# A change to a kernel

A Trainium2 kernel in raw Bass for eight cores. Each change is traced through the code before it is run; then its result is given, and at the end why.

## The inputs

The reference program's inputs, by name, type and shape, before any split over the cores:

~~~text
L0_attn_x: float32 [4, 2048, 2048]
L0_attn_g_norm: float32 [2048]
L0_attn_Wq: float32 [2048, 2048]
L0_attn_Wkv: float32 [2048, 256]
L0_attn_Wout: float32 [2048, 2048]
L0_attn_g_out: float32 [2048]
L0_ffn_w_gate: float32 [8192, 2048]
L0_ffn_w_up: float32 [8192, 2048]
L0_ffn_w_down: float32 [2048, 8192]
~~~

## The kernel

This version passes the check below. Parts that the changes do not touch are left out, as marked.

~~~python
import itertools
import numpy as np
import ml_dtypes
from contextlib import ExitStack
import concourse.bass as bass
import concourse.mybir as mybir
from concourse.bass_utils import run_bass_kernel_spmd
F32 = mybir.dt.float32
BF16 = mybir.dt.bfloat16
I32 = mybir.dt.int32
F8 = mybir.dt.float8e4
AF = mybir.ActivationFunctionType
ALU = mybir.AluOpType
AX = mybir.AxisListType
BF = ml_dtypes.bfloat16
EPS = 1e-5
D, S, SA, I = 2048, 1024, 2048, 8192
DC, H, TT, TA, AC = 16, 16, 8, 16, 64
NSL = 128
SL_A, SL_B, SL_C, SL_D = 32, 28, 64, 24
N1 = SL_A + SL_B + SL_C + SL_D
KD = N1 - NSL
ND = 64 - KD
OT = 29
NKEEP, NRING = 6, 3
VALUES_AT = ((), (), (0,), (1,), (2,), (3,), (4, 5), (6,), (7,), (8,), (9,), (10, 11), (12,), (13,), (14,), (15,))
NW, NG, QG = 8, 8, 8
NY = 9
NLATE = 8
GLATE = 6
NTER = 64 - NLATE
NRES = 24
GRES = NRES // 8
MAGIC = 12582912.0
C_FW = float(np.float32(1.0) / np.float32(np.sqrt(np.float32(I))))
class Seq:
    def __init__(self, sem):
        self.sem, self.n = sem, 0
    def at(self, inst):
        inst.then_inc(self.sem, 1)
        self.n += 1
        return self.n
def build_program():
    nc = bass.Bass("TRN2", target_bir_lowering=False)
    def din(name, shape, dt=F32):
        return nc.dram_tensor(name, list(shape), dt, kind="ExternalInput").ap()
# ... lines 47 to 52 left out
    WoutG = din("WoutG", [4, 128, 4, D])
    WgT = din("WgT", [AC, 128, D])
    WuT = din("WuT", [AC, 128, D])
    WdT = din("WdT", [AC, 128, D])
    IDN = din("IDN", [128, 128], BF16)
    IDN32 = din("IDN32", [128, 128], F32)
    H128 = din("H128", [128, 128], BF16)
    H64x2 = din("H64x2", [128, 128], BF16)
    OUT = nc.dram_tensor("OUT", [S, D], F32, kind="ExternalOutput").ap().rearrange(
        "(t p) d -> t p d", p=128)
    s_scr = nc.dram_tensor("s_scr", [S, D], F32).ap().rearrange("(t p) d -> t p d", p=128)
    z1_scr = nc.dram_tensor("z1_scr", [NW, AC, 128, 256], BF16).ap()
    z1_rd = z1_scr.rearrange("w a (z q) f -> w (a z) q f", z=2)
    wd_scr = nc.dram_tensor("wd_scr", [128, AC, D], F8).ap()
    es = ExitStack()
    with es:
        def sbt(nm, shp, dt, st=es):
            return st.enter_context(nc.sbuf_tensor(nm, shp, dt))
        def sbt_top(nm, shp, dt, st=es):
            return st.enter_context(nc.sbuf_tensor(nm, shp, dt, side="right"))
        def pst(nm, shp, dt, st=es):
            return st.enter_context(nc.psum_tensor(nm, shp, dt))
        def sem(nm):
            return es.enter_context(nc.semaphore(nm))
        def sems(nm, n):
            return [sem(f"{nm}{i}") for i in range(n)]
# ... lines 79 to 110 left out
        sid = sbt("sid", [128, 128], BF16, ph)
# ... lines 112 to 139 left out
        qn = sbt("qn", [128, 3, 512], BF16, pa)
# ... lines 141 to 156 left out
        ktp = pst("ktp", [128, 1024], BF16, pp)
        qp = [pst(f"qp{i}", [128, 512], F32, pp) for i in range(3)]
        qtp = pst("qtp", [128, 1024], BF16, pp)
# ... lines 160 to 218 left out
        var_rdy, std_rdy, nb_rdy, xab_rdy, xn_rdy = (sem("var_rdy"), sem("std_rdy"), sem("nb_rdy"),
                                                     sem("xab_rdy"), sem("xn_rdy"))
        xtr, xtr_ev, kv_mm, k_ev, v_ev, k_sq, k_tr, k_trev = (sem("xtr"), sem("xtr_ev"), sem("kv_mm"), sem("k_ev"),
                                                              sem("v_ev"), sem("k_sq"), sem("k_tr"), sem("k_trev"))
        k_std, k_sc = sem("k_std"), sem("k_sc")
        i_q, i_tr, i_trev, i_dg, i_bc, i_ai = (sem("i_q"), sem("i_tr"), sem("i_trev"), sem("i_dg"), sem("i_bc"),
                                               sem("i_ai"))
        q_mm, q_sq, q_ss, q_std, q_n, q_tr, q_trev = (sem("q_mm"), sem("q_sq"), sem("q_ss"), sem("q_std"),
                                                      sem("q_n"), sem("q_tr"), sem("q_trev"))
        s_mm, s_exp, a_use, av_mm, av_ev, o_tr, o_trev = (sem("s_mm"), sem("s_exp"), sem("a_use"), sem("av_mm"),
                                                          sem("av_ev"), sem("o_tr"), sem("o_trev"))
# ... lines 230 to 234 left out
        st_z1 = sems("st_z1", 2)
        ld_wk = sems("ld_wk", NKEEP)
        ld_wd, wd_abs, wd_sum, wd_bc, wd_thr = (sems("ld_wd", 3), sem("wd_abs"), sem("wd_sum"), sem("wd_bc"),
                                                sem("wd_thr"))
        wd_sgn, wd_q, st_wd = sem("wd_sgn"), sem("wd_q"), sems("st_wd", 2)
        ld_wd8, ld_z1 = sems("ld_wd8", NG), sems("ld_z1", 3)
        z2_mm, z2_ev, z_q, z_s2 = sem("z2_mm"), sem("z2_ev"), sem("z_q"), sem("z_s2")
        ld_wl, wl_sgn, wl_q = sems("ld_wl", 3), sem("wl_sgn"), sem("wl_q")
        zm_rdy, zm_mm, zs_rdy, zs_mm = sem("zm_rdy"), sem("zm_mm"), sem("zs_rdy"), sem("zs_mm")
        t_ev, d_use, d_mm, d_silu, d_mul, o_rdy = (sem("t_ev"), sem("d_use"), sem("d_mm"), sem("d_silu"),
                                                  sem("d_mul"), sem("o_rdy"))
        ld_sx, st_o = sems("ld_sx", 2), sems("st_o", 2)
        def end_stage(eng):
            eng.drain().then_inc(stage_end, 1)
        def begin_stage(eng, k):
            eng.wait_ge(stage_end, 5 * k)
        def wd_items(oc):
            if oc < OT:
                return range(ND * oc // OT, ND * (oc + 1) // OT)
            if OT < oc < 63:
                return range(ND + NTER * (oc - OT - 1) // (62 - OT), ND + NTER * (oc - OT) // (62 - OT))
            return range(0)
        sum_slabs = [*range(5, NRES), *range(28, ND), 24, 25, 26, 27, 0, 1, 2, 3, 4]
        ternary_slabs = [24, 25, 26, 27, *range(NRES), *range(28, 8 * GLATE), *range(8 * GLATE + NLATE, AC)]
        def ring_place(n):
            if n < ND - NKEEP:
                return n
            if ND <= n < ND + NRING:
                return n - NKEEP - NRING
            return n - NKEEP - NKEEP - NRING if n >= ND + NRING + NKEEP else -1
        def kept_place(n):
            return n - ND + NKEEP if n < ND else n - ND - NRING
        def wd_tile(n):
            return wdraw[:, ring_place(n) % 3, :] if ring_place(n) >= 0 else wdk[:, kept_place(n), :]
        def wait_wd(eng, n):
            if ring_place(n) >= 0:
                eng.wait_ge(ld_wd[ring_place(n) % 3], 16 * (ring_place(n) // 3 + 1))
            else:
                eng.wait_ge(ld_wk[kept_place(n)], 16)
        def stored_place(j):
            return j if j < 4 else j - NRES if j >= 4 + NRES else -1
        def slabs_a(i):
            return range(SL_A * i // TA, SL_A * (i + 1) // TA)
        def slabs_b(u):
            return range(SL_A + SL_B * u // 32, SL_A + SL_B * (u + 1) // 32)
        def slabs_c(h):
            k0 = SL_A + SL_B
            return range(k0 + SL_C * h // H, k0 + SL_C * (h + 1) // H)
        def slabs_d(t):
            k0 = SL_A + SL_B + SL_C
            return range(k0 + 6 + 3 * t, k0 + 9 + 3 * t) if 0 <= t < 6 else range(k0, k0 + 6) if t < 0 else range(0)
        def slab_of(k):
            if k >= N1 - 4:
                return (0, 1, 64, 65)[k % 4]
            return k + 2 if k < 62 else k + 4
        def on_act(k):
            return k < SL_A or k >= SL_A + SL_B + SL_C or (k < SL_A + SL_B and k % 2 == 0)
        act_count = list(itertools.accumulate(int(on_act(k)) for k in range(N1)))
        dve_count = [k + 1 - n for k, n in enumerate(act_count)]
        def slab_out(k):
            n = slab_of(k)
            return wabs[:, n:n + 1] if n < NSL else wdabs[:, n - NSL:n - NSL + 1]
        def wait_slab_used(eng, k):
            if on_act(k):
                eng.wait_ge(m_act, act_count[k])
            else:
                eng.wait_ge(m_dve, dve_count[k])
        def wait_slab(eng, k):
            eng.wait_ge(ld_ring[k % 4], 16 * (k // 4 + 1))
        def sync_prog(sync):
            def ldslab(k):
                if k >= 4:
                    wait_slab_used(sync, k - 4)
                sync.dma_start(out=wraw[:, k % 4, :], in_=(WgT, WuT, WdT)[slab_of(k) // 64][slab_of(k) % 64 if slab_of(k) < NSL else slab_of(k) - NSL + ND]).then_inc(ld_ring[k % 4], 16)
            def ldx(i):
                if i >= 3:
                    if i - 3 < TT:
                        sync.wait_ge(i_q, i - 2)
                    else:
                        sync.wait_ge(xab_rdy, i - 2)
                sync.dma_start(out=xt[:, i % 3, :], in_=x_own[i] if i < TT else x_oth[i - TT]
                               ).then_inc(ld_x[i % 3], 16)
            ldx(0)
            sync.dma_start(out=sid[:], in_=IDN).then_inc(ld_const, 16)
            sync.dma_start(out=sid32[:], in_=IDN32).then_inc(ld_const, 16)
            sync.dma_start(out=sh128[:], in_=H128).then_inc(ld_const, 16)
# ... lines 321 to 342 left out
                        ldslab(k + 3)
                sync.wait_ge(n_rdy, t + 1)
                sync.dma_start(out=s_scr[t], in_=sT[:, t % 2, :]).then_inc(st_s[t % 2], 16)
            end_stage(sync)
            begin_stage(sync, 1)
            def ldgu(oc):
                for mi, w in enumerate((WgT, WuT)):
                    sl = 2 * mi + oc % 2
                    sync.wait_ge(w_q, 2 * (oc - 2) + mi + 1)
                    sync.dma_start(out=wraw[:, sl, :], in_=w[oc]).then_inc(ld_ring[sl], 16)
            def ldwd(k):
                r = ring_place(k)
                if r < 0:
                    sync.dma_start(out=wdk[:, kept_place(k), :], in_=WdT[sum_slabs[k]]).then_inc(ld_wk[kept_place(k)], 16)
                    return
                if 0 <= r - 3 < ND - NKEEP - NRING:
                    sync.wait_ge(wd_abs, r - 2)
                elif r >= 3:
                    held = r - 3 - (ND - NKEEP - NRING)
                    sync.wait_ge(wd_q, (held if held < NRING else held + NKEEP) + 1)
                sync.dma_start(out=wdraw[:, r % 3, :], in_=WdT[sum_slabs[k] if k < ND else ternary_slabs[k - ND]]
                               ).then_inc(ld_wd[r % 3], 16)
            def stz1(oc):
                sync.wait_ge(z_lo, oc + 1)
                sync.dma_start(out=z1_scr[:, oc, :, :].rearrange("w i f -> i w f"),
                               in_=z1st[:, oc % 2, :, :, :].rearrange("p w h t -> p w (h t)")
                               ).then_inc(st_z1[oc % 2], 16)
            ldwd(0)
            ldwd(1)
            for oc in range(AC):
                if oc + 2 < AC:
                    ldgu(oc + 2)
                for k in wd_items(oc):
                    j = k - ND
                    if j >= 0 and stored_place(j) >= 0:
                        b = stored_place(j) % 2
                        sync.wait_ge(wd_q, j + 1)
                        sync.dma_start(out=wd_scr[:, ternary_slabs[j], :], in_=wd8s[:, b, :]).then_inc(st_wd[b], 16)
                    if k + 2 < ND:
                        ldwd(k + 2)
                    elif 1 <= j <= NRING:
                        ldwd(k + NKEEP + NRING - 1)
                    elif j > NKEEP + NRING and j + 2 < NTER:
                        ldwd(k + 2)
                if oc:
                    stz1(oc - 1)
            stz1(AC - 1)
            for b in range(2):
                sync.wait_ge(st_wd[b], 16 * (NTER - NRES) // 2)
                sync.wait_ge(st_z1[b], 16 * 32)
            end_stage(sync)
            begin_stage(sync, 2)
            def ldz1(m):
                if m >= 3:
                    sync.wait_ge(z2_mm, 2 * (m - 3) + 2)
                sync.dma_start(out=z1r[:, m % 3, :, :, :].rearrange("p q h t -> p q (h t)"),
                               in_=z1_rd[m // NG, :, (m % NG) * QG:(m % NG + 1) * QG, :]).then_inc(ld_z1[m % 3], 16)
            for m in range(NW * NG):
                ldz1(m)
                if NG - 1 <= m < NG - 1 + GLATE - GRES:
                    g = m - NG + 1 + GRES
                    sync.dma_start(out=wd8[:, (g - GRES) * QG:(g - GRES + 1) * QG, :],
                                   in_=wd_scr[:, g * QG:(g + 1) * QG, :]).then_inc(ld_wd8[g], 16)
        def gpsimd_prog(gpsimd):
            gpsimd.wait_ge(ld_x[0], 16)
            gpsimd.dma_start(out=wkv[:], in_=WkvG).then_inc(ld_wkv, 16)
            for g in range(4):
                if g < 2:
                    gpsimd.wait_ge(xab_rdy, 5 + 5 * g)
                else:
                    gpsimd.wait_ge(q_mm, 8 * (g - 1))
                gpsimd.dma_start(out=wq[:, g % 2, :, :], in_=WqG[g]).then_inc(ld_wq[g % 2], 16)
            gpsimd.wait_ge(q_mm, 32)
            gpsimd.wait_ge(q_trev, 32)
            gpsimd.dma_start(out=goB[:], in_=g_outB).then_inc(ld_go, 16)
            for g in range(4):
# ... lines 419 to 424 left out
            def ldsx(n):
                c = slice((n % 4) * 512, (n % 4 + 1) * 512)
                gpsimd.dma_start(out=sx[:, n % 2, 0, :], in_=s_scr[n // 4][:, c]).then_inc(ld_sx[n % 2], 16)
                gpsimd.dma_start(out=sx[:, n % 2, 1, :], in_=x_own[n // 4][:, c]).then_inc(ld_sx[n % 2], 16)
            gpsimd.wait_ge(ld_z1[2], 16)
            for i in range(NLATE):
                if i >= 3:
                    gpsimd.wait_ge(wl_q, i - 2)
                gpsimd.dma_start(out=wdr[:, i % 3, :], in_=WdT[8 * GLATE + i]).then_inc(ld_wl[i % 3], 16)
            gpsimd.wait_ge(wl_q, NLATE)
            gpsimd.dma_start(out=wd8e[:], in_=wd_scr[:, AC - QG:AC, :]).then_inc(ld_wd8[NG - 1], 16)
            for b in range(2):
                gpsimd.wait_ge(st_s[b], 16 * (TT // 2))
# ... lines 438 to 448 left out
        def tensor_prog(tensor):
            def mm(out, w, x, start, stop, skip=False):
                return tensor.matmul(out, w, x, start=start, stop=stop, skip_group_check=skip)
# ... lines 452 to 454 left out
            def k_transp(i):
                tensor.wait_ge(k_ev, i + 1)
                if i:
                    tensor.wait_ge(k_trev, i)
                tensor.transpose(ktp[:, 0:128], xab[:, i % 2, 0:128], sid[:]).then_inc(k_tr, 1)
            for i in range(TA):
                tensor.wait_ge(xab_rdy, i + 1)
                for g in range(2):
                    if 2 <= i <= TT + 1:
                        tensor.wait_ge(i_trev, 2 * (i - 2) + g + 1)
                    elif i:
                        tensor.wait_ge(xtr_ev, 2 * (i - 1) + g + 1)
                    for j in range(8):
                        c = g * 8 + j
                        t = tensor.transpose(tp[g][:, j * 128:(j + 1) * 128], xab[:, i % 2, c * 128:(c + 1) * 128],
                                             sid[:])
                    t.then_inc(xtr, 1)
                if i:
# ... lines 473 to 476 left out
                for c in range(DC):
                    lhs = xaT[:, c, i * 128:(i + 1) * 128] if i < TT else xoT[:, i % 2, c, :]
                    t = mm(kvp[:, 0:256], lhs, wkv[:, c, :], c == 0, c == DC - 1)
                t.then_inc(kv_mm, 1)
                if 1 <= i <= TT:
                    r = i - 1
                    tensor.wait_ge(i_q, r + 1)
                    for g in range(2):
                        for j in range(8):
                            c = g * 8 + j
                            t = tensor.transpose(tp[g][:, j * 128:(j + 1) * 128], qb[:, r % 2, c * 128:(c + 1) * 128],
                                                 sid[:])
                        t.then_inc(i_tr, 1)
                    tensor.wait_ge(i_dg, r + 1)
                    if r:
                        tensor.wait_ge(i_ai, r)
                    mm(qp[0][:, 0:128], ones32[:], dg[:], True, True).then_inc(i_bc, 1)
            k_transp(TA - 1)
            def q_transp(u):
                tensor.wait_ge(q_n, u + 1)
                if u:
                    tensor.wait_ge(q_trev, u)
                for j in range(4):
                    t = tensor.transpose(qtp[:, j * 128:(j + 1) * 128], qn[:, u % 3, j * 128:(j + 1) * 128], sid[:])
                t.then_inc(q_tr, 1)
            tensor.wait_ge(i_ai, TT)
            for u in range(32):
                hg, tt = u // 8, u % 8
                if tt == 0:
                    tensor.wait_ge(ld_wq[hg % 2], 16 * (hg // 2 + 1))
                if u >= 3:
                    tensor.wait_ge(q_n, u - 2)
                for c in range(DC):
                    t = mm(qp[u % 3][:, :], xaT[:, c, tt * 128:(tt + 1) * 128], wq[:, hg % 2, c, :],
                           c == 0, c == DC - 1)
                t.then_inc(q_mm, 1)
                if u >= 2:
                    q_transp(u - 2)
            q_transp(30)
            q_transp(31)
            def scores(n):
                h, kc = n // TA, n % TA
                if n >= 2:
                    tensor.wait_ge(s_exp, n - 1)
                for ns in range(2):
                    t = mm(psS[n % 2][:, ns * 512:(ns + 1) * 512], khT[:, kc * 128:(kc + 1) * 128],
                           qhT[:, h, ns * 512:(ns + 1) * 512], True, True)
                t.then_inc(s_mm, 1)
            def values(n):
                h, kc = n // TA, n % TA
                tensor.wait_ge(s_exp, n + 1)
                for b in range(3):
                    if kc == 0 and h:
                        tensor.wait_ge(av_ev, 3 * (h - 1) + b + 1)
                    for j in range(3 if b < 2 else 2):
                        q = 3 * b + j
                        t = mm(pav[b][:, j * 129:(j + 1) * 129], attnU[:, n % 8, q * 128:(q + 1) * 128],
                               vT1[:, kc, 0:129], kc == 0 and j == 0, kc == TA - 1, skip=True)
                    if kc == TA - 1:
                        t.then_inc(av_mm, 1)
                if kc < TA - 1:
                    t.then_inc(a_use, 1)
            def o_transp(h):
                tensor.wait_ge(av_ev, 3 * h + 3)
                if h:
                    tensor.wait_ge(o_trev, h)
                for q in range(TT):
                    t = tensor.transpose(pot[:, q * 128:(q + 1) * 128], oh[:, h % 2, q, :], sid[:])
                t.then_inc(o_tr, 1)
            tensor.wait_ge(k_trev, TA)
            tensor.wait_ge(q_trev, 32)
            scores(0)
            scores(1)
# ... lines 550 to 573 left out
            def chain(oc, mi):
                ps, done = ((pg, g_mm), (pu, u_mm))[mi]
                tensor.wait_ge(w_q, 2 * oc + mi + 1)
                if oc:
                    tensor.wait_ge((g_ev, y_rdy)[mi], oc)
                for c in range(DC):
                    for ns in range(2):
                        t = mm(ps[:, ns * 512:(ns + 1) * 512], wt[:, oc % 2, mi, c, :],
                               iaT[:, c, ns * 512:(ns + 1) * 512], c == 0, c == DC - 1)
                t.then_inc(done, 1)
            def hadamard(oc):
                tensor.wait_ge(y_lo, oc + 1)
                if oc:
                    tensor.wait_ge(z_lo, oc)
                for ns in range(2):
                    cols = slice(ns * 512, (ns + 1) * 512)
                    mm(pz[:, cols], sh128[:], yhi[:, oc % 2, cols], True, False)
                    t = mm(pz[:, cols], sh128[:], ylo[:, oc % 2, cols], False, True)
                t.then_inc(h_mm, 1)
            for oc in range(AC):
                chain(oc, 0)
                if oc > 0:
                    hadamard(oc - 1)
                if oc == OT:
                    tensor.wait_ge(wd_sum, 1)
                    mm(pm[:, 0:1], ones32[:], wsum[:, 2:3], True, True).then_inc(wd_bc, 1)
                chain(oc, 1)
            hadamard(AC - 1)
            end_stage(tensor)
            begin_stage(tensor, 2)
            def second(w, g):
                m = w * NG + g
                tensor.wait_ge(ld_z1[m % 3], 16 * (m // 3 + 1))
                for hb in range(2):
                    if m:
                        tensor.wait_ge(z2_ev, 2 * (m - 1) + hb + 1)
                    ps = pzw[hb][:, :].rearrange("p (q t) -> p q t", q=4)
                    mm(ps, sh64[:], z1r[:, m % 3, 4 * hb:4 * hb + 4, 0, :], True, False)
                    mm(ps, sh64[:], z1r[:, m % 3, 4 * hb:4 * hb + 4, 1, :], False, True).then_inc(z2_mm, 1)
            def max_to_tokens(w):
                tensor.wait_ge(zm_rdy, w + 1)
                mm(pq[w % 2][:, 0:128], zmx[:], sid32[:], True, True).then_inc(zm_mm, 1)
            def scale_to_rows(w):
                tensor.wait_ge(zs_rdy, w + 1)
                mm(pq[w % 2][:, 128:256], ones32[:], zmg[:], True, True).then_inc(zs_mm, 1)
            def down(w, g, half):
                if half == 0:
                    tensor.wait_ge(t_ev, w * NG + g + 1)
                    if w == 0 and GLATE <= g < NG - 1:
                        tensor.wait_ge(wl_q, 8 * (g - GLATE) + 8)
                    elif w == 0 and g >= GRES:
                        tensor.wait_ge(ld_wd8[g], 16)
                ks = range(4 * half, 4 * half + 4)
                by_bank = (g, half) in ((0, 0), (NG - 1, 1))
                for k, n in [(k, n) for n in range(4) for k in ks] if by_bank else [(k, n) for k in ks for n in range(4)]:
                    q = g * QG + k
                    wrow = wd8k[:, q, :] if q < NRES else wd8[:, q - NRES, :] if q < AC - QG else wd8e[:, q - AC + QG, :]
                    if q == 0 and w:
                        tensor.wait_ge(d_silu, 4 * (w - 1) + n + 1)
                    t = mm(pd[:, n * 512:(n + 1) * 512], y2T[:, (w * NG + g) % NY, k, :], wrow[:, n * 512:(n + 1) * 512],
                           q == 0, q == AC - 1)
                    if q == AC - 1:
                        t.then_inc(d_mm, 1)
                if half == 1 and g < NG - 1:
                    t.then_inc(d_use, 1)
            for g in range(NG):
                second(0, g)
            max_to_tokens(0)
            scale_to_rows(0)
            for w in range(NW):
                late = 6 if w == 0 else 0
                if w + 1 < NW and late == 0:
                    second(w + 1, 0)
                for s in range(2 * NG):
                    down(w, s // 2, s % 2)
                    if w + 1 < NW:
                        if 0 <= s + 1 - late < NG:
                            second(w + 1, s + 1 - late)
                        if s == (13 if w == 0 and late > 3 else 11 if w == 0 else 8):
                            max_to_tokens(w + 1)
                        if s == (14 if w == 0 and late > 3 else 12 if w == 0 else 9):
                            scale_to_rows(w + 1)
        def vector_prog(vector):
            vq = Seq(vsem)
            def after(n):
                vector.wait_ge(vsem, n)
            vector.memset(ones32[:], 1.0).then_inc(ones_rdy, 1)
            vector.memset(nmag[:], -MAGIC)
            vector.memset(epsB[:, 0:1], EPS)
            vector.memset(epsB[:, 1:2], EPS * EPS)
            vector.memset(epsB[:, 2:3], 1e-12 / 16.0)
            vector.memset(epsB[:, 3:4], 1e-12 / 4096.0).then_inc(ones_rdy, 1)
            vector.memset(vT1[:, :, 128:129], 1.0)
            vector.wait_ge(ld_const, 80)
            def moments(i):
                p = i % 2
                vector.wait_ge(ld_x[i % 3], 16 * (i // 3 + 1))
                for c in range(4):
                    n = vq.at(vector.bn_stats(stats6[:, p, c, :], xt[:, i % 3, c * 512:(c + 1) * 512]))
                after(n)
                if i >= 2:
                    vector.wait_ge(nb_rdy, i - 1)
                    vector.wait_ge(std_rdy, i - 1)
                vector.bn_aggr(stats2[:, p, :], stats6[:, p, :, :]).then_inc(var_rdy, 1)
            def rscales(i):
                p = i % 2
                vector.wait_ge(std_rdy, i + 1)
                if i >= 2:
                    vector.wait_ge(xab_rdy, i - 1)
                    vector.wait_ge(xn_rdy, min(i - 1, TT))
                after(vq.at(vector.reciprocal(rstd[:, p, :], sqv[:, p, :])))
                vector.tensor_scalar(nbias[:, p, :], rstd[:, p, :], stats2[:, p, 0:1], -1.0, ALU.mult, ALU.mult
                                     ).then_inc(nb_rdy, 1)
            def quantize(i):
                b = i % 2
                xs = xt[:, i % 3, :]
                vector.wait_ge(xn_rdy, i + 1)
                after(vq.at(vector.tensor_reduce(amaxv[:], xs, AX.X, ALU.max, apply_absolute_value=True)))
                after(vq.at(vector.tensor_scalar_max(amaxv[:], amaxv[:], EPS)))
                n = vq.at(vector.tensor_scalar_mul(ainv_all[:, i:i + 1], amaxv[:], 1.0 / 128.0))
# ... lines 694 to 703 left out
            def x_evict(i):
                for g in range(2):
                    dst = xaT[:, g * 8:g * 8 + 8, i * 128:(i + 1) * 128] if i < TT else xoT[:, i % 2, g * 8:g * 8 + 8, :]
                    vector.wait_ge(xtr, 2 * i + g + 1)
                    if i - 2 >= TT:
                        vector.wait_ge(kv_mm, i - 1)
                    vector.tensor_mul(dst, tp[g][:, :].rearrange("p (c t) -> p c t", c=8),
                                      gT[:, g * 8:g * 8 + 8].rearrange("p (c o) -> p c o", o=1).broadcast_to([128, 8, 128])
                                      ).then_inc(xtr_ev, 1)
            def kv_evict(i):
                vector.wait_ge(kv_mm, i + 1)
                vector.wait_ge(xtr, 2 * i + 2)
                vector.tensor_copy(xab[:, i % 2, 0:128], kvp[:, 0:128]).then_inc(k_ev, 1)
                vector.tensor_copy(vT1[:, i, 0:128], kvp[:, 128:256]).then_inc(v_ev, 1)
            def k_evict(i):
                vector.wait_ge(k_tr, i + 1)
                vector.tensor_copy(khT[:, i * 128:(i + 1) * 128], ktp[:, 0:128]).then_inc(k_trev, 1)
            def a_evict(i):
                vector.wait_ge(i_bc, i + 1)
                vector.tensor_copy(aivB[:, i * 128:(i + 1) * 128], qp[0][:, 0:128]).then_inc(i_ai, 1)
# ... lines 724 to 741 left out
            def slab_sum(k):
                wait_slab(vector, k)
                vector.tensor_reduce(slab_out(k), wraw[:, k % 4, :], AX.X, ALU.add, apply_absolute_value=True
                                     ).then_inc(m_dve, 1)
# ... lines 746 to 765 left out
            def o_evict(h):
                vector.wait_ge(o_tr, h + 1)
                vector.tensor_copy(qhT[:, h, :], pot[:, :]).then_inc(o_trev, 1)
# ... lines 769 to 813 left out
            vector.wait_ge(m_bc, 1)
            after(vq.at(vector.tensor_scalar(mB[:, 0:2], pwo[0][:, 0:2], 1.0 / (I * D), EPS, ALU.mult, ALU.max)))
            vector.tensor_scalar_mul(thrB[:, 0:2], mB[:, 0:2], 0.5)
            vector.wait_ge(i_ai, TT)
# ... lines 818 to 822 left out
            def tern(oc):
                for mi in range(2):
                    sl = 2 * mi + oc % 2
                    vector.wait_ge(w_sgn, 2 * oc + mi + 1)
                    if oc >= 2:
                        vector.wait_ge((g_mm, u_mm)[mi], oc - 1)
                    vector.scalar_tensor_tensor(wt[:, oc % 2, mi, :, :], wraw[:, sl, :], thrB[:, mi:mi + 1],
                                                wsg[:, mi, :], ALU.is_gt, ALU.min, saturate=False).then_inc(w_q, 1)
            def y_low(oc):
                vector.wait_ge(y_hi, oc + 1)
                if oc >= 2:
                    vector.wait_ge(h_mm, oc - 1)
                vector.tensor_sub(ylo[:, oc % 2, :], yv[:], yhi[:, oc % 2, :]).then_inc(y_lo, 1)
            def z_low(oc):
                vector.wait_ge(z_hi, oc + 1)
                if oc >= 2:
                    vector.wait_ge(st_z1[oc % 2], 16 * (oc // 2))
                pzw3 = pz[:, :].rearrange("p (w f) -> p w f", w=NW)
                vector.tensor_sub(z1st[:, oc % 2, :, 1, :], pzw3, z1st[:, oc % 2, :, 0, :]).then_inc(z_lo, 1)
            def ternary_down(items):
                for k in items:
                    if k >= ND:
                        j = k - ND
                        vector.wait_ge(wd_sgn, j + 1)
                        s = stored_place(j)
                        if s >= 2:
                            vector.wait_ge(st_wd[s % 2], 16 * (s // 2))
                        if 4 <= j <= NRING + NKEEP:
                            vector.wait_ge(wd_q, j)
                        vector.scalar_tensor_tensor(wd8s[:, s % 2, :] if s >= 0 else wd8k[:, ternary_slabs[j], :], wd_tile(k),
                                                    thrB[:, 2:3], wdsg[:, j % 2, :], ALU.is_gt, ALU.min, saturate=False
                                                    ).then_inc(wd_q, 1)
            tern(0)
            for oc in range(AC):
                b = oc % 2
                if oc:
                    y_low(oc - 1)
                if oc + 1 < AC:
                    tern(oc + 1)
                if oc == OT:
                    vector.wait_ge(wd_abs, ND)
                    vector.tensor_reduce(wsum[:, 2:3], wdabs[:], AX.X, ALU.add).then_inc(wd_sum, 1)
                vector.wait_ge(g_mm, oc + 1)
                if oc >= 2:
                    vector.wait_ge(g_silu, oc - 1)
                vector.tensor_mul(gs[:, b, :], pg[:, :], aivB[:]).then_inc(g_ev, 1)
                if oc == OT:
                    vector.wait_ge(wd_bc, 1)
                    after(vq.at(vector.tensor_scalar(mB[:, 2:3], pm[:, 0:1], 1.0 / (I * D), EPS, ALU.mult, ALU.max)))
                    vector.tensor_scalar_mul(md128[:], mB[:, 2:3], 1.0 / 128.0)
                    vector.tensor_scalar_mul(thrB[:, 2:3], mB[:, 2:3], 0.5).then_inc(wd_thr, 1)
# ... lines 874 to 881 left out
                ternary_down(wd_items(oc)[1:])
            y_low(AC - 1)
            z_low(AC - 1)
            end_stage(vector)
            begin_stage(vector, 2)
            def zmax(w, g):
                vector.wait_ge(z2_ev, 2 * (w * NG + g) + 2)
                rows = z2[:, g, :].rearrange("p (q t) -> p t q", q=QG)
                if g == 0:
                    vq.at(vector.tensor_reduce(zmx[:], rows, AX.X, ALU.max, apply_absolute_value=True))
                else:
                    after(vq.n)
                    after(vq.at(vector.tensor_reduce(zmg[:], rows, AX.X, ALU.max, apply_absolute_value=True)))
                    t = vector.tensor_max(zmx[:], zmx[:], zmg[:])
                    if g == NG - 1:
                        t.then_inc(zm_rdy, 1)
                    else:
                        vq.at(t)
            def scales(w):
                vector.wait_ge(zm_mm, w + 1)
                after(vq.at(vector.tensor_reduce(zm1[:], pq[w % 2][:, 0:128], AX.X, ALU.max)))
                after(vq.at(vector.tensor_mul(zm1[:], zm1[:], amu[:, w:w + 1])))
                after(vq.at(vector.tensor_scalar_max(zt2[:, w:w + 1], zm1[:], EPS)))
                after(vq.at(vector.reciprocal(zr[:], zt2[:, w:w + 1])))
                after(vq.at(vector.tensor_mul(zsc[:, w % 2:w % 2 + 1], zr[:], amu128[:, w:w + 1])))
                vector.tensor_scalar_mul(zmg[:], sid32[:], zsc[:, w % 2:w % 2 + 1]).then_inc(zs_rdy, 1)
                vector.tensor_mul(s2md[:, w:w + 1], zt2[:, w:w + 1], md128[:]).then_inc(z_s2, 1)
                vector.wait_ge(zs_mm, w + 1)
            def quant(w, g):
                rows = z2[:, g, :].rearrange("p (q t) -> p q t", q=QG)
                scale = pq[w % 2][:, 128:256].rearrange("p (o t) -> p o t", o=1).broadcast_to([128, QG, 128])
                after(vq.at(vector.tensor_mul(rows, rows, scale)))
                vector.tensor_scalar(z2[:, g, :], z2[:, g, :], 127.0, MAGIC, ALU.min, ALU.add).then_inc(z_q, 1)
            def residual(n):
                vector.wait_ge(d_silu, n + 1)
                vector.wait_ge(ld_sx[n % 2], 32 * (n // 2 + 1))
                vector.tensor_mul(sx[:, n % 2, 0, :], sx[:, n % 2, 0, :], sil[:, n % 3, :]).then_inc(d_mul, 1)
                vector.wait_ge(d_mul, n + 1)
                vector.tensor_add(sx[:, n % 2, 1, :], sx[:, n % 2, 1, :], sx[:, n % 2, 0, :]).then_inc(o_rdy, 1)
            def ternary_late(i):
                vector.wait_ge(wl_sgn, i + 1)
                vector.scalar_tensor_tensor(wd8[:, 8 * GLATE - NRES + i, :], wdr[:, i % 3, :], thrB[:, 2:3], wsl[:],
                                            ALU.is_gt, ALU.min, saturate=False).then_inc(wl_q, 1)
            zmax(0, 0)
            zmax(0, 1)
            zmax(0, 2)
            ternary_late(0)
            zmax(0, 3)
            zmax(0, 4)
            ternary_late(1)
            zmax(0, 5)
            zmax(0, 6)
            zmax(0, 7)
            scales(0)
            quant(0, 0)
            quant(0, 1)
            ternary_late(2)
            quant(0, 2)
            quant(0, 3)
            ternary_late(3)
            quant(0, 4)
            quant(0, 5)
            ternary_late(4)
            quant(0, 6)
            ternary_late(5)
            quant(0, 7)
            ternary_late(6)
            zmax(1, 0)
            ternary_late(7)
            zmax(1, 1)
            zmax(1, 2)
            zmax(1, 3)
            zmax(1, 4)
            zmax(1, 5)
            zmax(1, 6)
            zmax(1, 7)
            scales(1)
            for g in range(NG):
                quant(1, g)
                if g == 2:
                    residual(0)
                    residual(1)
            for w in range(1, NW + 1):
# ... lines 965 to 973 left out
                if w + 1 < NW:
# ... lines 975 to 977 left out
                    for g in range(NG):
                        quant(w + 1, g)
        def scalar_prog(scalar):
            def slab_sum(k, dump):
                wait_slab(scalar, k)
                if k:
                    scalar.wait_ge(m_act, act_count[k] - 1)
                scalar.activation(dump[:], wraw[:, k % 4, :], AF.Abs, accum_out=slab_out(k)).then_inc(m_act, 1)
            def deviation(i):
                p = i % 2
                scalar.wait_ge(var_rdy, i + 1)
                if i >= 2:
                    scalar.wait_ge(nb_rdy, i - 1)
                scalar.activation(sqv[:, p, 0:1], stats2[:, p, 1:2], AF.Sqrt, bias=epsB[:, 0:1])
                scalar.activation(sqv[:, p, 1:2], stats2[:, p, 1:2], AF.Sqrt, bias=epsB[:, 1:2], scale=1.0 + EPS
                                  ).then_inc(std_rdy, 1)
            def normalize(i):
                p, xs = i % 2, xt[:, i % 3, :]
                scalar.wait_ge(nb_rdy, i + 1)
                if i >= 2:
                    scalar.wait_ge(k_tr, i - 1)
                scalar.activation(xab[:, p, :], xs, AF.Identity, bias=nbias[:, p, 1:2], scale=rstd[:, p, 1:2]
                                  ).then_inc(xab_rdy, 1)
                if i < TT:
                    scalar.wait_ge(xab_rdy, i + 1)
                    scalar.activation(xs, xs, AF.Identity, bias=nbias[:, p, 0:1], scale=rstd[:, p, 0:1]
                                      ).then_inc(xn_rdy, 1)
# ... lines 1005 to 1016 left out
                        scalar.wait_ge(i_tr, 2 * (i - 1) + g + 1)
                        scalar.copy(iaT[:, g * 8:g * 8 + 8, (i - 1) * 128:i * 128],
                                    tp[g][:, :].rearrange("p (c t) -> p c t", c=8)).then_inc(i_trev, 1)
                scalar.wait_ge(v_ev, i + 1)
                if i:
                    scalar.wait_ge(k_sq, i)
                scalar.activation(ksqd[:], kvp[:, 0:128], AF.Square, accum_out=kss[:, i:i + 1]).then_inc(k_sq, 1)
                for k in ks[1:]:
                    slab_sum(k, dumpA)
            scalar.wait_ge(k_sq, TA)
            scalar.activation(ksc[:], kss[:], AF.Sqrt, bias=epsB[:, 2:3], scale=1.0 / 16.0).then_inc(k_std, 1)
            def q_evict(u):
                hg, tt = u // 8, u % 8
                scalar.wait_ge(q_tr, u + 1)
                scalar.copy(qhT[:, hg * 4:hg * 4 + 4, tt * 128:(tt + 1) * 128],
                            qtp[:, 0:512].rearrange("p (h t) -> p h t", h=4)).then_inc(q_trev, 1)
            for u in range(32):
                p = u % 2
                if u >= 3:
                    q_evict(u - 3)
                scalar.wait_ge(q_mm, u + 1)
                if u >= 2:
                    scalar.wait_ge(q_ss, u - 1)
                scalar.activation(qsq[:, p, :], qp[u % 3][:, :], AF.Square).then_inc(q_sq, 1)
                scalar.wait_ge(q_ss, u + 1)
                if u >= 2:
                    scalar.wait_ge(q_n, u - 1)
                scalar.activation(qsd[:, p, :], qss[:, p, :], AF.Sqrt, bias=epsB[:, 3:4], scale=1.0 / 16.0
                                  ).then_inc(q_std, 1)
                for k in slabs_b(u):
                    if on_act(k):
# ... lines 1048 to 1051 left out
            for n in range(H * TA):
                scalar.wait_ge(s_mm, n + 1)
                if n >= 8:
                    m = n - 8
                    if m % TA == TA - 1:
                        scalar.wait_ge(av_mm, 3 * (m // TA) + 3)
                    else:
                        scalar.wait_ge(a_use, (TA - 1) * (m // TA) + m % TA + 1)
                scalar.activation(attnU[:, n % 8, :], psS[n % 2][:, :], AF.Exp, scale=ksc[:, n % TA:n % TA + 1]
# ... lines 1061 to 1080 left out
            def sign(oc):
                for mi in range(2):
                    sl = 2 * mi + oc % 2
                    scalar.wait_ge(ld_ring[sl], 16 * (N1 // 4 + oc // 2))
                    if oc:
                        scalar.wait_ge(w_q, 2 * (oc - 1) + mi + 1)
                    scalar.activation(wsg[:, mi, :], wraw[:, sl, :], AF.Sign, bias=thrB[:, mi:mi + 1]
                                      ).then_inc(w_sgn, 1)
            def y_high(oc):
                scalar.wait_ge(y_rdy, oc + 1)
                if oc >= 2:
                    scalar.wait_ge(h_mm, oc - 1)
                scalar.copy(yhi[:, oc % 2, :], yv[:]).then_inc(y_hi, 1)
            def z_high(oc):
                scalar.wait_ge(h_mm, oc + 1)
                if oc >= 2:
                    scalar.wait_ge(st_z1[oc % 2], 16 * (oc // 2))
                scalar.copy(z1st[:, oc % 2, :, 0, :], pz[:, :].rearrange("p (w f) -> p w f", w=NW)).then_inc(z_hi, 1)
            sign(0)
            for oc in range(AC):
# ... lines 1101 to 1104 left out
                for k in wd_items(oc):
                    wait_wd(scalar, k)
                    if k < ND:
                        if k:
                            scalar.wait_ge(wd_abs, k)
                        scalar.activation(wdsg[:, 0, :], wd_tile(k), AF.Abs, accum_out=wdabs[:, KD + k:KD + k + 1]
                                          ).then_inc(wd_abs, 1)
                    else:
                        j = k - ND
                        if j == 0:
                            scalar.wait_ge(wd_thr, 1)
                            scalar.wait_ge(wd_abs, ND)
                        if j >= 2:
                            scalar.wait_ge(wd_q, j - 1)
                        scalar.activation(wdsg[:, j % 2, :], wd_tile(k), AF.Sign, bias=thrB[:, 2:3]
                                          ).then_inc(wd_sgn, 1)
# ... lines 1121 to 1124 left out
                if oc:
                    z_high(oc - 1)
            y_high(AC - 1)
            z_high(AC - 1)
            end_stage(scalar)
            begin_stage(scalar, 2)
            def silus(w):
                scalar.wait_ge(z_s2, w + 1)
                for n in range(4 * w, 4 * w + 4):
                    scalar.wait_ge(d_mm, n + 1)
                    if n >= 3:
                        scalar.wait_ge(d_mul, n - 2)
                    scalar.activation(sil[:, n % 3, :], pd[:, (n % 4) * 512:(n % 4 + 1) * 512], AF.Silu,
                                      scale=s2md[:, w:w + 1]).then_inc(d_silu, 1)
            def t_evict(w, g):
                m = w * NG + g
                scalar.wait_ge(z_q, m + 1)
                if m >= NY:
                    used = m - NY
                    if used % NG == NG - 1:
                        scalar.wait_ge(d_mm, 4 * (used // NG + 1))
                    else:
                        scalar.wait_ge(d_use, (NG - 1) * (used // NG) + used % NG + 1)
                scalar.activation(y2T[:, m % NY, :, :], z2[:, g, :].rearrange("p (q t) -> p q t", q=QG), AF.Identity,
                                  bias=nmag[:, 0:1]).then_inc(t_ev, 1)
            def z_evict(w, g):
                m = w * NG + g
                for hb in range(2):
                    scalar.wait_ge(z2_mm, 2 * m + hb + 1)
                    if w:
                        scalar.wait_ge(t_ev, m - NG + 1)
                    scalar.copy(z2[:, g, hb * 512:(hb + 1) * 512], pzw[hb][:, :]).then_inc(z2_ev, 1)
            def sign_late(i):
                scalar.wait_ge(ld_wl[i % 3], 16 * (i // 3 + 1))
                if i:
                    scalar.wait_ge(wl_q, i)
                scalar.activation(wsl[:], wdr[:, i % 3, :], AF.Sign, bias=thrB[:, 2:3]).then_inc(wl_sgn, 1)
            z_evict(0, 0)
            z_evict(0, 1)
            sign_late(0)
            z_evict(0, 2)
            z_evict(0, 3)
            sign_late(1)
            z_evict(0, 4)
            z_evict(0, 5)
            z_evict(0, 6)
            sign_late(2)
            z_evict(0, 7)
            t_evict(0, 0)
            t_evict(0, 1)
            sign_late(3)
            t_evict(0, 2)
            t_evict(0, 3)
            sign_late(4)
            t_evict(0, 4)
            t_evict(0, 5)
            sign_late(5)
            t_evict(0, 6)
            sign_late(6)
            t_evict(0, 7)
            sign_late(7)
            z_evict(1, 0)
            z_evict(1, 1)
            z_evict(1, 2)
            z_evict(1, 3)
            z_evict(1, 4)
            z_evict(1, 5)
            z_evict(1, 6)
            z_evict(1, 7)
            for w in range(NW):
                if w == 0:
                    scalar.wait_ge(wl_q, NLATE)
                elif w + 1 < NW:
                    for g in range(NG):
                        z_evict(w + 1, g)
                if 0 < w < NW - 1:
                    for g in range(NG):
                        t_evict(w + 1, g)
                elif w == 0:
                    for g in range(3):
                        t_evict(1, g)
                silus(w)
                if w == 0:
                    for g in range(3, NG):
                        t_evict(1, g)
        block = es.enter_context(nc.Block())
        block.tensor(tensor_prog)
# ... lines 1212 to 1216 left out
def _hadamard(n):
    h = np.array([[1.0]], dtype=np.float32)
    while h.shape[0] < n:
        h = np.block([[h, h], [h, -h]])
    return h.astype(np.float32)
def _slabs(w):
    w = np.asarray(w, np.float32).reshape(AC, 128, DC, 128)
    return np.ascontiguousarray(w.transpose(0, 3, 2, 1)).reshape(AC, 128, D)
def _down_rows(w):
    w = np.asarray(w, np.float32).reshape(D, AC, 2, 64)
    return np.ascontiguousarray(w.transpose(3, 1, 2, 0)).reshape(64, 128, D)
def kernel(L0_attn_x, L0_attn_g_norm, L0_attn_Wq, L0_attn_Wkv, L0_attn_Wout,
           L0_attn_g_out, L0_ffn_w_gate, L0_ffn_w_up, L0_ffn_w_down):
    X = np.ascontiguousarray(np.asarray(L0_attn_x, dtype=np.float32))
# ... lines 1231 to 1261 left out
~~~

## The check

Each version is built for the chip and then run in the instruction-level simulator with its race detector on. The run must end, and the outputs must be finite and agree with the reference within bounds. A version can fail by a data race, a semaphore race, a deadlock, NaN or inf, wrong values, a read of memory that it has not written, or a refusal by the build. The simulator fills memory that was never written with NaN and refuses most reads of bytes that still belong to an earlier tile.

## Change 1, to the kernel above

~~~diff
--- before.py
+++ after.py
@@ -21,7 +21,7 @@
 N1 = SL_A + SL_B + SL_C + SL_D
 KD = N1 - NSL
 ND = 64 - KD
-OT = 29
+OT = 27
 NKEEP, NRING = 6, 3
 VALUES_AT = ((), (), (0,), (1,), (2,), (3,), (4, 5), (6,), (7,), (8,), (9,), (10, 11), (12,), (13,), (14,), (15,))
 NW, NG, QG = 8, 8, 8
@@ -248,22 +248,37 @@
             eng.drain().then_inc(stage_end, 1)
         def begin_stage(eng, k):
             eng.wait_ge(stage_end, 5 * k)
+        def ternary_count(x):
+            n = NRING + 2 * NKEEP
+            return 2 * x if 2 * x <= n else n + (NTER - n) * (2 * x - n) // (2 * (62 - OT) - n)
         def wd_items(oc):
             if oc < OT:
                 return range(ND * oc // OT, ND * (oc + 1) // OT)
             if OT < oc < 63:
-                return range(ND + NTER * (oc - OT - 1) // (62 - OT), ND + NTER * (oc - OT) // (62 - OT))
+                return range(ND + ternary_count(oc - OT - 1), ND + ternary_count(oc - OT))
             return range(0)
         sum_slabs = [*range(5, NRES), *range(28, ND), 24, 25, 26, 27, 0, 1, 2, 3, 4]
-        ternary_slabs = [24, 25, 26, 27, *range(NRES), *range(28, 8 * GLATE), *range(8 * GLATE + NLATE, AC)]
+        loaded = [*range(28, 8 * GLATE), *range(8 * GLATE + NLATE, AC)]
+        ternary_slabs = [24, 25, 26]
+        for pair in zip((27, 0, 1, 2, 3, 4), loaded):
+            ternary_slabs += pair
+        for pair in itertools.zip_longest(range(5, NRES), loaded[NKEEP:]):
+            ternary_slabs += [slab for slab in pair if slab is not None]
+        stored = [j for j in range(NTER) if ternary_slabs[j] >= NRES]
+        kept = {NRING + 2 * i: i for i in range(NKEEP)}
         def ring_place(n):
-            if n < ND - NKEEP:
-                return n
-            if ND <= n < ND + NRING:
-                return n - NKEEP - NRING
-            return n - NKEEP - NKEEP - NRING if n >= ND + NRING + NKEEP else -1
+            if n < ND:
+                return n if n < ND - NKEEP else -1
+            j = n - ND
+            if j < NRING:
+                return ND - NKEEP - NRING + j
+            return -1 if j in kept else ND - NKEEP + len([i for i in range(NRING, j) if i not in kept])
         def kept_place(n):
-            return n - ND + NKEEP if n < ND else n - ND - NRING
+            return n - ND + NKEEP if n < ND else kept[n - ND]
+        ring_items = [n for n in range(ND + NTER) if ring_place(n) >= 0]
+        ring_loads = [n for n in ring_items if not ND <= n < ND + NRING]
+        def ring_holder(n):
+            return max([i for i in ring_items if ring_place(i) == ring_place(n) - 3], default=-1)
         def wd_tile(n):
             return wdraw[:, ring_place(n) % 3, :] if ring_place(n) >= 0 else wdk[:, kept_place(n), :]
         def wait_wd(eng, n):
@@ -272,7 +287,7 @@
             else:
                 eng.wait_ge(ld_wk[kept_place(n)], 16)
         def stored_place(j):
-            return j if j < 4 else j - NRES if j >= 4 + NRES else -1
+            return stored.index(j) if j in stored else -1
         def slabs_a(i):
             return range(SL_A * i // TA, SL_A * (i + 1) // TA)
         def slabs_b(u):
@@ -355,11 +370,11 @@
                 if r < 0:
                     sync.dma_start(out=wdk[:, kept_place(k), :], in_=WdT[sum_slabs[k]]).then_inc(ld_wk[kept_place(k)], 16)
                     return
-                if 0 <= r - 3 < ND - NKEEP - NRING:
-                    sync.wait_ge(wd_abs, r - 2)
-                elif r >= 3:
-                    held = r - 3 - (ND - NKEEP - NRING)
-                    sync.wait_ge(wd_q, (held if held < NRING else held + NKEEP) + 1)
+                held = ring_holder(k)
+                if held >= ND:
+                    sync.wait_ge(wd_q, held - ND + 1)
+                elif held >= 0:
+                    sync.wait_ge(wd_abs, held + 1)
                 sync.dma_start(out=wdraw[:, r % 3, :], in_=WdT[sum_slabs[k] if k < ND else ternary_slabs[k - ND]]
                                ).then_inc(ld_wd[r % 3], 16)
             def stz1(oc):
@@ -380,10 +395,9 @@
                         sync.dma_start(out=wd_scr[:, ternary_slabs[j], :], in_=wd8s[:, b, :]).then_inc(st_wd[b], 16)
                     if k + 2 < ND:
                         ldwd(k + 2)
-                    elif 1 <= j <= NRING:
-                        ldwd(k + NKEEP + NRING - 1)
-                    elif j > NKEEP + NRING and j + 2 < NTER:
-                        ldwd(k + 2)
+                    for n in ring_loads:
+                        if j >= 1 and ring_holder(n) == k - 1:
+                            ldwd(n)
                 if oc:
                     stz1(oc - 1)
             stz1(AC - 1)
@@ -494,10 +508,12 @@
             k_transp(TA - 1)
             def q_transp(u):
                 tensor.wait_ge(q_n, u + 1)
-                if u:
-                    tensor.wait_ge(q_trev, u)
+                if u >= 2:
+                    tensor.wait_ge(q_trev, u - 1)
+                elif u:
+                    tensor.wait_ge(k_trev, TA)
                 for j in range(4):
-                    t = tensor.transpose(qtp[:, j * 128:(j + 1) * 128], qn[:, u % 3, j * 128:(j + 1) * 128], sid[:])
+                    t = tensor.transpose((qtp, ktp)[u % 2][:, j * 128:(j + 1) * 128], qn[:, u % 3, j * 128:(j + 1) * 128], sid[:])
                 t.then_inc(q_tr, 1)
             tensor.wait_ge(i_ai, TT)
             for u in range(32):
@@ -641,7 +657,7 @@
             max_to_tokens(0)
             scale_to_rows(0)
             for w in range(NW):
-                late = 6 if w == 0 else 0
+                late = 6 if w == 0 else 3 if w == 1 else 0
                 if w + 1 < NW and late == 0:
                     second(w + 1, 0)
                 for s in range(2 * NG):
@@ -649,9 +665,9 @@
                     if w + 1 < NW:
                         if 0 <= s + 1 - late < NG:
                             second(w + 1, s + 1 - late)
-                        if s == (13 if w == 0 and late > 3 else 11 if w == 0 else 8):
+                        if s == 8 + late - late // 6:
                             max_to_tokens(w + 1)
-                        if s == (14 if w == 0 and late > 3 else 12 if w == 0 else 9):
+                        if s == 9 + late - late // 6:
                             scale_to_rows(w + 1)
         def vector_prog(vector):
             vq = Seq(vsem)
@@ -847,7 +863,7 @@
                         s = stored_place(j)
                         if s >= 2:
                             vector.wait_ge(st_wd[s % 2], 16 * (s // 2))
-                        if 4 <= j <= NRING + NKEEP:
+                        if s < 0 and j <= 15:
                             vector.wait_ge(wd_q, j)
                         vector.scalar_tensor_tensor(wd8s[:, s % 2, :] if s >= 0 else wd8k[:, ternary_slabs[j], :], wd_tile(k),
                                                     thrB[:, 2:3], wdsg[:, j % 2, :], ALU.is_gt, ALU.min, saturate=False
@@ -925,21 +941,21 @@
             zmax(0, 0)
             zmax(0, 1)
             zmax(0, 2)
-            ternary_late(0)
             zmax(0, 3)
             zmax(0, 4)
-            ternary_late(1)
             zmax(0, 5)
             zmax(0, 6)
             zmax(0, 7)
+            ternary_late(0)
             scales(0)
             quant(0, 0)
             quant(0, 1)
+            ternary_late(1)
+            quant(0, 2)
             ternary_late(2)
-            quant(0, 2)
             quant(0, 3)
+            quant(0, 4)
             ternary_late(3)
-            quant(0, 4)
             quant(0, 5)
             ternary_late(4)
             quant(0, 6)
@@ -1029,7 +1045,7 @@
                 hg, tt = u // 8, u % 8
                 scalar.wait_ge(q_tr, u + 1)
                 scalar.copy(qhT[:, hg * 4:hg * 4 + 4, tt * 128:(tt + 1) * 128],
-                            qtp[:, 0:512].rearrange("p (h t) -> p h t", h=4)).then_inc(q_trev, 1)
+                            (qtp, ktp)[u % 2][:, 0:512].rearrange("p (h t) -> p h t", h=4)).then_inc(q_trev, 1)
             for u in range(32):
                 p = u % 2
                 if u >= 3:
@@ -1161,22 +1177,22 @@
                 scalar.activation(wsl[:], wdr[:, i % 3, :], AF.Sign, bias=thrB[:, 2:3]).then_inc(wl_sgn, 1)
             z_evict(0, 0)
             z_evict(0, 1)
-            sign_late(0)
             z_evict(0, 2)
             z_evict(0, 3)
-            sign_late(1)
             z_evict(0, 4)
             z_evict(0, 5)
+            sign_late(0)
             z_evict(0, 6)
-            sign_late(2)
             z_evict(0, 7)
+            sign_late(1)
             t_evict(0, 0)
             t_evict(0, 1)
+            sign_late(2)
+            t_evict(0, 2)
             sign_late(3)
-            t_evict(0, 2)
             t_evict(0, 3)
+            t_evict(0, 4)
             sign_late(4)
-            t_evict(0, 4)
             t_evict(0, 5)
             sign_late(5)
             t_evict(0, 6)
~~~

### Trace

1. The diff in order.
- `OT` goes 29 to 27, moving the down-weight mean and the split in `wd_items`.
- `ternary_count` spreads the 56 ternary items.
- `ternary_slabs`, `stored`, `kept`, `ring_place`, `kept_place`, `ring_holder` and `stored_place` reorder slabs over `wdraw`, `wdk`, `wd8s` and `wd8k`.
- `ldwd` and its call site take waits and trigger points from `ring_holder` (`wd_abs`, `wd_q`, `ld_wd`).
- `q_transp` and `q_evict` alternate PSUM tiles `qtp` and `ktp`, with new waits on `q_trev` and `k_trev`.
- `late` becomes 3 at w=1, moving `second`, `max_to_tokens` and `scale_to_rows`.
- The `wd_q` self-wait condition in `ternary_down` changes.
- `ternary_late` and `sign_late` move among the w=0 calls.

2. Counts. N1=148, KD=20, ND=44, NTER=56. `loaded` has 20+8=28 entries. `ternary_slabs` has 3+12+19+22=56, and covers 0..47 and 56..63 once each. `ternary_count`: x=7 gives 14, x=8 gives 15+41·1//55=15, x=9 gives 17, x=35 gives 15+41=56. Thus oc=28..62 cover j=0..55, at most two per trip. Sums: 44·27//27=44, all before oc=27. ACT therefore reaches `wd_abs`=44 in trip 26, before vector needs it in trip 27, and tensor's `wd_sum` wait follows. The counts close.

3. Does each tile hold the slab its ternary item names? `sum_slabs[35..37]`=24,25,26 sit at places 35..37, and j=0..2 map to the same places and slabs. `sum_slabs[38..43]`=27,0,1,2,3,4 are kept at 0..5. `kept`={3:0,5:1,7:2,9:3,11:4,13:5}, and `ternary_slabs` at those j is 27,0,1,2,3,4. They match.

4. Ring places: j=4→38, 6→39, 8→40, 10→41, 12→42, 14→43, 15→44, 16→45, 55→84. Holders: place 38 has candidates items 35 and 44, and `max` picks 44; 39→45, 40→46, 41→j4, 44→j10, 45→j12, 46→j14, 47→j15. Sum loads keep `wd_abs` at r-2, since held is r-3.
Sync triggers: j=1 loads item j4, j=2 loads j6, j=3 loads j8, j=5 loads j10, 7→j12, 9→j14, 11→j15, 13→j16, 15→j17, 16→j18, 53→j55. Every item of `ring_loads` is loaded once, in increasing place.

5. Can sync block on an item whose load is behind it? At j it may wait `wd_q` ≥ j+1 for the store. Item j's load was issued at an earlier trigger in every case above, the tightest being two items ahead. The load's own wait, `wd_q` ≥ held+1=j, is already below that. `ldgu(oc+2)` needs `tern(oc)`, which vector issues in trip oc-1. No cycle appears. Each `ld_wd` slot is reloaded only after the holder's `wd_abs`, which follows ACT's `wait_wd`, or, for a ternary holder, its `wd_q`, which follows ACT's `wait_wd`, `wd_sgn` and the vector read, so a threshold cannot be met by a neighbouring DMA.

6. Stores: `stored` has 4+28=32 entries, 16 per parity. The final wait is 16·32//2=256, equal to 16 stores. Vector for s≥2 waits `st_wd[s%2]` ≥ 16·(s//2), meaning store s-2 is finished. Stage 2 reads slabs 24..47 and 56..63 from `wd_scr`, exactly the stored ones.

7. The old condition `4 <= j <= NRING + NKEEP` suggests that `wd8k` may share bytes with `wdk`; the allocation is left out. Does the new order preserve safety whatever the overlay? Before, slab s (0..4) was written at j=s+4 after kept places 0..s were finished, while reading place s+1. Now slab s is written at j=5+2s, waiting `wd_q` ≥ 5+2s, which covers item 3+2s, place s; it reads place s+1. The relation is the same. Slab 5 is at j=15, waiting `wd_q` ≥ 15, past j=13, the last kept read. Later slabs inherit that wait. ACT's Sign reads precede each `wd_q`. Nothing is exposed beyond the previous layout.

8. `q_transp`: u=0 writes `qtp`, first use. u=1 writes `ktp[:,0:512]` after `k_trev` ≥ 16, so the last vector read of that tile is over. u=2 waits `q_trev` ≥ 1 (evict 0, same tile); u=3 waits 2 (evict 1); u=31 waits 30 (evict 29). Both tiles are 1024 bf16, 2 KiB, one bank each, so a TensorE write of one and an ACT read of the other use different banks, as the Trainium skill's PSUM page requires. ACT reads the same `(qtp, ktp)[u % 2]` after `q_tr` ≥ u+1. The bf16 transposes have even, aligned runs, which that page says land in place.
Could `k_trev` ≥ 16 at q_transp(1) hang? `k_transp(15)` is issued before the q loop. The vector line that calls `k_evict(15)` is left out, so its place against the q work is not visible. Nothing printed puts it behind `q_n`.
`qn` reuse is unaffected: q_mm for u still follows q_transp(u-3) in tensor order, and matmuls complete in program order.

9. Stage 2, w=0: triggers 8+6-1=13 and 14, as before. w=1: second(2,g) at s=2..9, max at 11, scale at 12. w≥2: 8 and 9. ACT at w=1 runs z_evict(2,0..7), needing second(2,7) at s=9; the downs before that need only t_ev(1,≤4) and d_silu of w=0, both earlier on ACT. zmax(2,7) then frees max at s=11, and scales(2) frees s=12. t_evict(2,7) has used=14 and waits `d_use` ≥ 7+6+1=14, down(1,6,1) at s=13, past both. silus(1) follows, needing d_mm 5..8. `pq[0]` is rewritten only after zm_rdy=3, behind quant(0) reads. The residual lines inside the vector loop are left out. No cycle in the printed part.

10. Late slabs. ACT: ze0-5, sl0, ze6, ze7, sl1, te0, te1, sl2, te2, sl3, te3, te4, sl4, te5, sl5, te6, sl6, te7, sl7. Vector: zmax0-7, tl0, scales, q0, q1, tl1, q2, tl2, q3, q4, tl3, q5, tl4, q6, tl5, q7, tl6, zmax(1,0), tl7.
sl1 needs tl0, which needs ze7 and sl0, both earlier. te0 needs q0 after tl0. sl2 needs tl1, after q1, with sl1 done. te2 needs q2 behind tl1. sl3 needs tl2 with sl2 done. sl4 needs tl3 after q4. te5 needs q5 behind tl3. sl5 needs tl4, with sl4 done; te6 needs q6; sl6 needs tl5; te7 needs q7; sl7 needs tl6. zmax(1,0) needs ze(1,0) after sl7, and sl7 needs only tl6, already issued. It drains. The single `wsl` stays protected by `wl_q` ≥ i, and `wdr` load i waits `wl_q` ≥ i-2.

11. Weighing. No fault was found in the printed lines. The riskiest new access is the q transpose into `ktp`, closed at its first write by `tensor.wait_ge(k_trev, TA)` and afterwards by `q_trev` ≥ u-1. The next is `wd8k` over possible `wdk` bytes, closed by `if s < 0 and j <= 15`. What remains is the unseen place of `k_evict(15)` and the unseen residual order. The forecast is that the version passes.

Verdict before the run: it passes the check (chance of passing: 88 in 100).

### Result

The version passed the check. It also gave the right result on a Trainium2 chip.

## Why change 1 passed

A near version failed with a data race:

~~~text
PsumBankConflict: PSUM bank conflict (core 0): Activation READ(qtp) and the earlier PE WRITE(qtp) both use PSUM bank 7, partitions 0-31, and nothing orders them: the earlier instruction is PE instruction #736 and engine Activation is only synchronized with PE instructions through #716.
Prior Instruction I-920 :  PE Matmult out=[dt.bfloat16@qtp_set+896:[[1024, 128], [1, 128]]] in=[dt.bfloat16@sid_set:[[128, 128], [1, 128]], dt.bfloat16@qn_set+896:[[1536, 128], [1, 128]]] start_tensor_calc=True stop_tensor_calc=True is_transpose=True tile_size=(128, 128) tile_position=(0, 0)  update:S[q_tr]++1
[cut]
~~~

From that version to this one:

~~~diff
--- before.py
+++ after.py
@@ -511,6 +511,8 @@
                 if u >= 2:
                     tensor.wait_ge(q_trev, u - 1)
+                elif u:
+                    tensor.wait_ge(k_trev, TA)
                 for j in range(4):
-                    t = tensor.transpose(qtp[:, (u % 2 * 4 + j) * 128:(u % 2 * 4 + j + 1) * 128], qn[:, u % 3, j * 128:(j + 1) * 128], sid[:])
+                    t = tensor.transpose((qtp, ktp)[u % 2][:, j * 128:(j + 1) * 128], qn[:, u % 3, j * 128:(j + 1) * 128], sid[:])
                 t.then_inc(q_tr, 1)
             tensor.wait_ge(i_ai, TT)
@@ -1044,5 +1046,5 @@
                 scalar.wait_ge(q_tr, u + 1)
                 scalar.copy(qhT[:, hg * 4:hg * 4 + 4, tt * 128:(tt + 1) * 128],
-                            qtp[:, u % 2 * 512:(u % 2 + 1) * 512].rearrange("p (h t) -> p h t", h=4)).then_inc(q_trev, 1)
+                            (qtp, ktp)[u % 2][:, 0:512].rearrange("p (h t) -> p h t", h=4)).then_inc(q_trev, 1)
             for u in range(32):
                 p = u % 2
~~~

The change could most easily have broken at the two q transposes in flight. `q_transp(u)` waits only for evict u-2, so PE may write unit u+1 while ScalarE copies unit u out. What makes that legal is `(qtp, ktp)[u % 2]` on both sides: each tile is 1024 bf16, 2 KiB, one PSUM bank.

The near version instead put both units in `qtp`, at `u % 2 * 4 + j`. Its message names Activation READ(qtp) against the PE write at `qtp_set+896`, bank 7, and the write's input `qn_set+896` is slot 1, j=3. The wait had reached PE #716; the write is #736. The gap is 20, one trip of 16 matmuls and 4 transposes. Most likely the pair is evict 0 and transpose 1. The columns were disjoint, the bank was not.

The deciding rule, in the message and on the skill's PSUM page, is that two engines must be ordered per bank and quadrant, not per address. Unit u-2 in the same tile is held by `tensor.wait_ge(q_trev, u - 1)`. The added `tensor.wait_ge(k_trev, TA)` guards the first write into `ktp` against the last vector copy out of it. No run shown removes that line alone.

The trace in hindsight. The forecast was right. Step 8 decided it: one bank per tile, evict u-2 waited for, and `k_trev` at 16 before the first write into `ktp`.

Recounted: 44 sums by trip 26, 56 ternary items, 32 stores giving 256 per parity, j=55 at place 84, and `d_use` 14 met at s=13 in w=1.

Three steps leaned on left-out lines. Step 7 did not see how `wd8k` and `wdk` are allocated, step 8 did not see where `k_evict(15)` stands, and step 9 did not see the residual order. The pass shows that none of these hangs or races under the check. It does not show whether `wd8k` and `wdk` really overlap.

To carry over. When a transpose target is double-buffered so that TensorE may write one half while ScalarE reads the other, check that the halves lie in different PSUM banks, since disjoint columns of one bank still conflict. Where the second buffer is a tile used earlier, also find the wait for its last earlier reader.
